# A change to a kernel

A Trainium2 kernel in raw Bass. Each change is traced through the code before it is run; then its result is given, and at the end why.

## The inputs

The reference program's inputs, by name, type and shape:

~~~text
L0_attn_x: float32 [4, 1024, 128]
L0_attn_w_q: float32 [128, 128]
L0_attn_w_k: float32 [128, 128]
L0_attn_w_v: float32 [128, 128]
L0_ffn_wg: float32 [128, 8]
L0_ffn_W: float32 [8, 128, 128]
L0_ffn_b: float32 [8, 128]
L1_attn_Wu: float32 [128, 128]
L1_attn_bu: float32 [128]
L1_attn_Wv: float32 [128, 128]
L1_attn_bv: float32 [128]
L1_attn_W1: float32 [64, 64]
L1_attn_b1: float32 [64]
L1_attn_W2: float32 [64, 64]
L1_attn_b2: float32 [64]
L1_attn_W3: float32 [64, 128]
L1_attn_b3: float32 [128]
L1_attn_Wo: float32 [128, 128]
L1_attn_bo: float32 [128]
L1_ffn_Wg: float32 [128, 8]
L1_ffn_W1: float32 [8, 128, 256]
L1_ffn_b1: float32 [8, 256]
L1_ffn_W2: float32 [8, 256, 128]
L1_ffn_b2: float32 [8, 128]
~~~

## The kernel

This version passes the check below. Parts that the changes do not touch are left out, as marked.

~~~python
from contextlib import ExitStack
import numpy as np
import concourse.bass as bass
from concourse import mybir
F32 = mybir.dt.float32
BF16 = mybir.dt.bfloat16
I32 = mybir.dt.int32
ALU = mybir.AluOpType
ACT = mybir.ActivationFunctionType
X = mybir.AxisListType.X
P = 128
D = 128
B, L = 4, 1024
T = B * L
NT = T // P
J = L // P
# ... lines 17 to 22 left out
UNROLL = 8
# ... lines 24 to 27 left out
KS = (0, 4, 2, 10, 1, 9, 5, 13)
NC = len(KS)
# ... lines 30 to 33 left out
HALF = 2
W = (B // HALF) * D
# ... lines 36 to 47 left out
def dft_matrices():
    t = np.arange(P)
    fw = np.zeros((NC, 4, P, P))
    iv = np.zeros((NC, 4, P, P))
# ... lines 52 to 92 left out
def constants():
    c = np.zeros((P, NCONST), np.float32)
    p = np.arange(P)
    put = lambda name, v: c.__setitem__((slice(None), slice(*CONST[name])), np.broadcast_to(v, (P, CONST[name][1] - CONST[name][0])))
    put("ident", np.eye(P))
    put("before", (p[:, None] < p[None, :]))
    put("mask", np.where(p[None, :] > p[:, None], -1e38, 0.0))
    e = np.arange(E)
    put("rank", np.repeat(E - e, NT))
    put("e_cap", np.repeat(e * CAP, NT))
    put("carry", np.tile(np.arange(NT) > 0, E))
    t = np.arange(L, dtype=np.float32).reshape(J, P).T
    put("decay", 0.5 * np.exp(np.float32(-0.01) * t))
    put("minus_half", -0.5)
    put("tile_no", np.repeat(np.arange(TILES1), E))
    token = np.arange(T).reshape(NT, P).T
    c = c.view(np.int32)
    for name, v in (("token", token), ("token2", 2 * token), ("token2b", 2 * token + 1)):
        c[:, slice(*CONST[name])] = v
    return c.view(np.float32)
R0_REL, R0_OH, R0_CUM = 2, 6, 11
R1_REL, R1_M2, R1_OH, R1_CUM = 17, 22, 27, 33
RAD_F = 22
N_FILL = (TILES0 + TILES1 + NT) // 8
N_L1W = 2 + E + 4
# ... lines 118 to 124 stand in the diff
ADD_AT = 21
W1_RING = 4
RING = (16, 12)
POOL_SUMS = (2, 5)
LAYER_TURNS = 16 * TILES0 // RING[0]
def turn(l, n):
    return 16 * (n // RING[l] + 1) + l * LAYER_TURNS
def projections_at(n):
    at = {1: [(0, 1)]}
    for b in range(1, B):
        at[J * b - 4] = [(b, 0)]
# ... lines 136 to 152 stand in the diff
            return ([("yt", 4 * h + k)] if k < 4 else []) + ([("wo", 4 * h + k - 1)] if k else [])
    return []
def two_layer_kernel(nc, x_in, cst_in, rope_in, fw_in, iv_in, pe_in, wqk_in, wvg_in, w0_in, b0_in,
                     fsmall_in, wv_in, wu_in, wg1_in, bvuo_in, wo_in,
                      w1_in, b1_in, w2_in, b2_in, out):
    ctx = ExitStack()
    with ctx:
        def sb(name, shape, dt=F32):
            return ctx.enter_context(nc.sbuf_tensor(name, shape, dt))
        def ps(name, shape):
            return ctx.enter_context(nc.psum_tensor(name, shape, F32))
        def sem(name):
            return ctx.enter_context(nc.semaphore(name))
        slots0 = nc.dram_tensor("slots0", (SLOTS0, ROWW), F32, kind="Internal").ap()
        slots1 = nc.dram_tensor("slots1", (SLOTS1, ROWW), F32, kind="Internal").ap()
        moe0 = nc.dram_tensor("moe0", (T, D), F32, kind="Internal").ap()
        moe1 = nc.dram_tensor("moe1", (2 * T, D), F32, kind="Internal").ap()
        xres = sb("xres", [P, NT, D])
        row = sb("row", [P, NT, ROWW])
        xT = sb("xT", [P, T])
        cst = sb("cst", [P, NCONST])
        identb = sb("identb", [P, P], BF16)
        beforeb = sb("beforeb", [P, P], BF16)
        maskb = sb("maskb", [P, P], BF16)
        onesb = sb("onesb", [P, P], BF16)
# ... lines 178 to 188 left out
        mats = sb("mats", [P, NC, 4, P])
        hspec = sb("hspec", [P, NC, 2, D])
# ... lines 191 to 197 left out
        ys = sb("ys", [P, UNROLL, D])
        xsT = sb("xsT", [P, 2, P])
        hT = sb("hT", [P, 2, 2, P])
# ... lines 201 to 203 left out
        xsT0 = [hT[:, :, :, :].rearrange("p n f q -> p (n f q)"), late[:, 0:GROUP * P]]
# ... lines 205 to 242 left out
        negmax = part(NT)
        rsum = part(NT)
        rrec = part(NT)
        y0 = part(J * D, "p (j d) -> p j d", d=D)
        qk = [part(2 * L, "p (a m) -> p a m", a=2) for _ in range(2)]
        rtmp = part(2 * 512, "p (a m) -> p a m", a=2)
        prob = [part(L) for _ in range(2)]
        pT = [part(L, "p (j q) -> p j q", q=P) for _ in range(2)]
        hx, ht = (w1[:, :, :].rearrange("p e h -> p (e h)")[:, n * L:(n + 1) * L] for n in range(2))
        hg, pe_sb = (w2[:, :, :].rearrange("p e h -> p (e h)")[:, n * L:(n + 1) * L] for n in range(2))
        fw_small = w1r[:, :, :].rearrange("p n h -> p (n h)")[:, 0:2 * FO + D + 2]
        filt_v, filt_spec = ys, hspec
        filt_pm = hx.rearrange("p (a j w) -> p a j w", a=2, w=D)
        filt_ej = ht[:, 0:4 * D].rearrange("p (s x w) -> p s x w", s=2, w=D)
        filt_uv = hg[:, 0:4 * D].rearrange("p (s a w) -> p s a w", s=2, w=D)
        f1w, f2w = fw_small[0:FO, 0:FO], fw_small[0:FO, FO:2 * FO]
        f3w = fw_small[0:FO + 1, 2 * FO:2 * FO + D]
        f1b, f2b = fw_small[0:FO, 2 * FO + D:2 * FO + D + 1], fw_small[0:FO, 2 * FO + D + 1:2 * FO + D + 2]
        place[0] = 0
        uu = part(NT * D, "p (i d) -> p i d", d=D)
        vv = [part(J * W, "p (j w) -> p j w", w=W) for _ in range(HALF)]
        spec0 = part(NC * 2 * W)
        spec = [a.rearrange("p (c a w) -> p c a w", a=2, w=W) for a in (spec0, xT[:, :])]
        yT = spec0
        moe_back = [a[:, n * 1024:(n + 1) * 1024].rearrange("p (i k d) -> p i k d", k=2, d=D)
# ... lines 268 to 274 stand in the diff
        w0_rows = w0[:, :, :].rearrange("p e d -> p (e d)")[:, 0:4 * ROWW].rearrange("p (n w) -> p n w", w=ROWW)
        row_slots = [[xs[:, m, :] for m in range(UNROLL)] + [a[:, m, :] for m in range(RING[l] - UNROLL)]
                     for l, a in enumerate((w1r_rows, w0_rows))]
        S = [ps(f"psS{n}", [P, 2, 512]) for n in range(2)]
        TP = [ps(f"psT{n}", [P, 512]) for n in range(2)]
        O = [ps(f"psO{n}", [P, 512]) for n in range(2)]
        SB = [S[0][:, 0, :], S[0][:, 1, :], S[1][:, 0, :], S[1][:, 1, :]]
        TO = [TP[0][:, :], TP[1][:, :], O[0][:, :], O[1][:, :]]
        def col(name, shape=None, **kw):
            a = cst[:, CONST[name][0]:CONST[name][1]]
            return a.rearrange(shape, **kw) if shape else a
        def ei(a):
            return a[:, :, :].rearrange("p e i -> p i e")
        def flat(a):
            return a[:, :, :].rearrange("p e i -> p (e i)")
        def over_e(a):
            return a[:, :].unsqueeze(1).to_broadcast([P, E, NT])
        ident = col("ident")
        x_loaded = [sem(f"x_loaded{g}") for g in range(B)]
        cst_loaded = sem("cst_loaded")
        w_a_loaded = sem("w_a_loaded")
        filt_loaded = sem("filt_loaded")
        fw_loaded = sem("fw_loaded")
        rope_loaded = sem("rope_loaded")
        moe0_w_loaded = sem("moe0_w_loaded")
        l1_w_loaded = sem("l1_w_loaded")
        b2_loaded = sem("b2_loaded")
        iv_loaded = [sem(f"iv_loaded{c}") for c in range(NC)]
# ... lines 303 to 329 left out
        hspec_done = sem("hspec_done")
        rt = sem("rt")
# ... lines 332 to 355 left out
        e_h = sem("e_h")
# ... lines 357 to 362 left out
        uv_taken = sem("uv_taken")
# ... lines 364 to 369 left out
        rad = sem("rad")
        x_full = sem("x_full")
        pmul = sem("pmul")
        x_free = sem("x_free")
        y_ready = sem("y_ready")
        b_full = sem("b_full")
        b_free = sem("b_free")
        conv_done = sem("conv_done")
        yt_full = sem("yt_full")
        yt_free = sem("yt_free")
        wo_full = sem("wo_full")
        wo_done = sem("wo_done")
        back_loaded = [sem(f"back_loaded{n}") for n in range(NT // 4)]
        gated2 = sem("gated2")
        out_a = sem("out_a")
        out_ready = sem("out_ready")
        pool_gated = sem("pool_gated")
        pool_added = sem("pool_added")
        out_ready_pool = sem("out_ready_pool")
        stored = sem("stored")
        T_USES, O_USES = [], []
        for n in range(NT):
            T_USES += [("p", n, c) for c in range((n % J + 4) // 4)]
            if n == FILT_RADIX_AT - 1:
                T_USES += [("h", 0), ("h", 1)]
            if n in (FILT_DFT_AT, FILT_DFT_AT + 1):
                T_USES += [("f", 2 * (n - FILT_DFT_AT) + u) for u in range(2)]
            if n:
                O_USES.append(("o", n - 1))
# ... lines 399 to 405 stand in the diff
        O_USES += [("o", NT - 1), ("g", B - 1)]
        T_AT = {use: u for u, use in enumerate(T_USES)}
        O_AT = {use: u for u, use in enumerate(O_USES)}
        SECOND = [n for n in range(NT) if n % J >= 4]
        def t_bank(*use):
            return TP[T_AT[use] % 2]
        def o_bank(*use):
            return O[O_AT[use] % 2]
        def pt_full_at(n, c):
            return sum(use[0] == "p" for use in T_USES[:T_AT[("p", n, c)] + 1])
        def wait_emptied(eng, uses, u):
            if u < 2:
                return
            kind, n, *c = uses[u - 2]
            if kind == "p":
                eng.wait_ge(*((pt_dve, SECOND.index(n) + 1) if c[0] else (pt_act, n + 1)))
            else:
                if kind == "t":
                    n += 2 * B
# ... lines 425 to 431 stand in the diff
            C_USES.append(("wo", 4 * h + 3))
        C_AT = {use: u for u, use in enumerate(C_USES)}
        def c_bank(*use):
            return SB[2 + C_AT[use] % 2]
        def wait_c_emptied(eng, *use):
            if C_AT[use] >= 2:
                kind, n = C_USES[C_AT[use] - 2]
                eng.wait_ge({"inv": b_free, "yt": yt_free, "wo": wo_done}[kind], n + 1)
        S_USES = [("pr", 0), ("pr", 1), ("s", 0)]
        for n in range(NT):
            for b, h in projections_at(n):
                S_USES += [("pr", 4 * b + 2 * h + u) for u in range(2)]
            if n + 1 < NT:
                S_USES.append(("s", n + 1))
        LAST_S, seen = {}, {}
        for use in S_USES:
            slot = use[1] % 2 if use[0] == "s" else (use[1] + 1) % 2
            LAST_S[use] = seen.get(slot)
            seen[slot] = use
        def wait_sent_back(eng, l, n):
            eng.wait_ge(sent_back[n % RING[l]], turn(l, n))
        def wait_hidden(eng, n):
            eng.wait_ge(e_hd if n % 2 else e_ha, n // 2 + 1)
        def radix_forward(eng, steps, count, v, a, pm_, ej_, uv_):
# ... lines 456 to 520 left out
        def _(sp):
            xv = x_in.rearrange("b (j p) d -> b p j d", p=P)
            for g in range(B):
                sp.dma_start(xres[:, J * g:J * (g + 1), :], xv[g]).then_inc(x_loaded[g], 16)
                if g == 0:
                    sp.dma_start(cst[:, :], cst_in).then_inc(cst_loaded, 16)
                    sp.dma_start(wvg, wvg_in).then_inc(w_a_loaded, 16)
            sp.dma_start(mats[:, :, :, :], fw_in).then_inc(fw_loaded, 16)
            sp.dma_start(wqk, wqk_in).then_inc(rope_loaded, 16)
            sp.dma_start(rope, rope_in).then_inc(rope_loaded, 16)
            sp.dma_start(w0[:, :, :], w0_in).then_inc(moe0_w_loaded, 16)
            sp.dma_start(y0.rearrange("p j d -> p (j d)"), b0_in.rearrange("e d -> (e d)").partition_broadcast(P)).then_inc(moe0_w_loaded, 16)
            sp.dma_start(b2[:, :, :].rearrange("p e d -> p (e d)"), b2_in.rearrange("e d -> (e d)").partition_broadcast(P)).then_inc(b2_loaded, 16)
            sp.dma_start(bias[:, :], bvuo_in.partition_broadcast(P)).then_inc(b2_loaded, 16)
            sp.wait_ge(fill_ready, 2)
            for dst, n in ((slots0, TILES0), (slots1, TILES1)):
                for i in range(0, n, 8):
                    sp.dma_start(dst[i * P:(i + 8) * P, :].rearrange("(i p) w -> p i w", p=P),
                                 xs[:, :, :]).then_inc(prefilled, 16)
            for i in range(0, NT, 8):
                sp.dma_start(moe0[i * P:(i + 8) * P, :].rearrange("(i p) w -> p i w", p=P),
                             xs[:, :, 0:D]).then_inc(prefilled, 16)
            def expert_rows(l, src, n_tiles):
                for m, slot in enumerate(row_slots[l]):
                    sp.dma_start(slot, src[m * P:(m + 1) * P, :]).then_inc(xs_loaded[m], 16)
                with sp.Fori(1, n_tiles // RING[l]) as it:
                    for m, slot in enumerate(row_slots[l]):
                        sp.wait_ge(sent_back[m], it * 16 + l * LAYER_TURNS)
                        n = it * RING[l] + m
                        sp.dma_start(slot, src[bass.ds(n * P, P), :]).then_inc(xs_loaded[m], 16)
            sp.wait_ge(rad_f, RAD_F)
            for a, b in ((w1[:, :, 0:H1], w1_in.rearrange("e d h -> d e h")), (w1[:, :, H1:H1 + 2], b1_in),
                         (w2[:, :, :].rearrange("p e (f o) -> p e f o", f=2), w2_in.rearrange("e (f p) o -> p e f o", p=P)),
                         (wv[:, :], wv_in), (wu[:, :], wu_in), (wg1[:, :], wg1_in), (wo[:, :], wo_in)):
                for e in (range(E) if b.ndim == 4 else [None]):
                    sp.dma_start(a if e is None else a[:, e], b if e is None else b[:, e]).then_inc(l1_w_loaded, 16)
            sp.wait_ge(prefilled, 16 * N_FILL)
            sp.wait_ge(sent0, 16 * NT)
            expert_rows(0, slots0, TILES0)
            for m in range(RING[0]):
                sp.wait_ge(sent_back[m], LAYER_TURNS)
            for g in range(B):
                if g:
# ... lines 564 to 570 stand in the diff
            expert_rows(1, slots1, TILES1)
            for m in range(RING[1]):
                sp.wait_ge(sent_back[m], LAYER_TURNS + 16 * (TILES1 // RING[1]))
            sp.wait_ge(wo_done, NT // 4)
            for q in range(NT // 4):
                sp.dma_start(moe_back[q], moe1[q * 1024:(q + 1) * 1024, :].rearrange(
                    "(i p k) d -> p i k d", p=P, k=2)).then_inc(back_loaded[q], 16)
            ov = out.rearrange("b (j p) d -> p (b j) d", p=P)
            for q in range(NT // 4):
                if q in POOL_SUMS:
                    sp.wait_ge(out_ready_pool, POOL_SUMS.index(q) + 1)
                else:
                    sp.wait_ge(out_ready, q - sum(r < q for r in POOL_SUMS) + 1)
                sp.dma_start(ov[:, 4 * q:4 * q + 4, :], xres[:, 4 * q:4 * q + 4, :]).then_inc(stored, 16)
            sp.wait_ge(stored, 16 * (NT // 4))
        @block.gpsimd
        def _(pool):
            pool.memset(xs[:, :, 0:D], 0.0).then_inc(fill_ready, 1)
            pool.memset(xs[:, :, D:ROWW].bitcast(I32), 1 << 24).then_inc(fill_ready, 1)
            pool.memset(onesb[:, :], 1.0).then_inc(ones_done, 1)
            pool.memset(ones8[:, :], 1.0).then_inc(ones_done, 1)
            pool.wait_ge(cst_loaded, 16)
            ids = row[:, :, D:ROWW].rearrange("p i w -> p (i w)").bitcast(I32)
            pool.tensor_copy(ids, col("token").bitcast(I32)).then_inc(ids_done, 1)
            def inverse_std(k, a=0, n=J):
                g = slice(J * (k % B) + a, J * (k % B) + a + n)
# ... lines 597 to 605 left out
            def send_back(l, n, dst, bound):
# ... lines 607 to 609 left out
                pool.indirect_dma_start(
                    dst[:, :], bass.IndirectOffsetOnAxis(ap=row_slots[l][m][:, D:ROWW].bitcast(I32), axis=0),
                    ys[:, n % UNROLL, :], None, bounds_check=bound, oob_is_err=False).then_inc(sent_back[m], 16)
# ... lines 613 to 641 left out
            for g in range(B):
                tiles = slice(J * g, J * g + J)
                if g < B - 1:
# ... lines 645 to 651 left out
                else:
                    inverse_std(B + g, 0, J // 2)
                    inverse_std(B + g, J // 2, J // 2)
                    break
                inverse_std(B + g)
                pool.wait_ge(rstd_done, J * (B + g + 1))
# ... lines 658 to 686 left out
        def _(act):
# ... lines 688 to 690 left out
            for o, name in ((identb, "ident"), (beforeb, "before"), (maskb, "mask")):
                act.activation(o[:, :], col(name), ACT.Copy).then_inc(casts_done, 1)
            def take_transposes(k0):
                for u in range(2):
                    act.wait_ge(tr_full, k0 + u + 1)
                    act.activation(xT[:, 512 * ((k0 + u) % 8):512 * ((k0 + u) % 8) + 512], TP[u][:, :],
                                   ACT.Copy).then_inc(tr_free, 1)
            def take_values(g):
                take_transposes(2 * g)
                for u in range(4):
# ... lines 701 to 704 left out
                    act.activation(vsb[:, i:i + 2, :], pv[:, :, 0:D], ACT.Copy)
                    act.activation(lg[:, :, i:i + 2].rearrange("p e i -> p i e"), pv[:, :, D:VGW],
                                   ACT.Copy).then_inc(vg_free, 1)
# ... lines 708 to 719 left out
            for g in range(B):
                take_values(g)
            filter_layer(1)
            act.wait_ge(rt, R0_REL)
            act.activation(flat(expl), flat(rel), ACT.Exp).then_inc(rt_exp, 1)
            filter_tanh(1)
            def filter_values():
                act.wait_ge(f_full, 3)
                for j in range(J):
                    act.activation(filt_v[:, j, :], t_bank("h", j // 4)[:, (j % 4) * D:(j % 4) * D + D], ACT.Copy,
                                   scale=col("decay")[:, j:j + 1]).then_inc(filt_v_done, 1)
            def filter_spectrum(u):
                act.wait_ge(fs_full, u + 1)
                act.activation(hspec[:, 2 * u:2 * u + 2, :, :].rearrange("p c a d -> p (c a d)"),
                               t_bank("f", u)[:, :], ACT.Copy).then_inc(fs_free, 1)
            def filter_class0():
                act.wait_ge(fs_free, 4)
                for a in range(2):
                    act.activation(hspec0[:, a, :, :], hspec[:, 0, a, :].unsqueeze(1).to_broadcast([P, 2, D]),
                                   ACT.Copy).then_inc(hspec_done, 1)
                act.wait_ge(hspec_done, 2)
                act.activation(hspec0[0:1, 1, :, :], hspec0[0:1, 1, :, :], ACT.Copy, scale=0.0).then_inc(hspec_done, 1)
                act.activation(hspec0[0:1, 0, 1, :], hspec[0:1, 0, 1, :], ACT.Copy).then_inc(hspec_done, 1)
            def split_bias(k):
# ... lines 744 to 746 left out
                act.activation(biasb[PARTS[k], :], bias[PARTS[k], :], ACT.Copy).then_inc(split_done, 1)
# ... lines 748 to 756 left out
            def take_pt(n):
# ... lines 758 to 761 left out
                act.activation(pT[n % 2][:, 0:k, :].rearrange("p j q -> p (j q)"), t_bank("p", n, 0)[:, 0:k * P],
                               ACT.Copy).then_inc(pt_act, 1)
            def norm_rows(g, third):
                act.wait_ge(nbias_done, g + 1)
                for i in range(J * g + 3 * third, J * g + min(3 * third + 3, J)):
                    act.activation(row[:, i, 0:D], xres[:, i, :], ACT.Identity, bias=nbias[:, i:i + 1],
                                   scale=rstd[:, i:i + 1]).then_inc(xn_done, 1)
            def take_gates(g):
                for u in (2 * g, 2 * g + 1):
                    act.wait_ge(tr_full, 2 * B + u + 1)
                    act.activation(xT[:, 512 * u:512 * u + 512], t_bank("t", u)[:, :], ACT.Copy).then_inc(tr_free, 1)
                act.wait_ge(g_full, g + 1)
                act.activation(lg[:, :, J * g:J * g + J].rearrange("p e i -> p i e"),
                               o_bank("g", g)[:, 0:J * E].rearrange("p (i e) -> p i e", e=E), ACT.Copy).then_inc(lg1_done, 1)
            exp_rows(0)
            for n in range(NT):
                take_pt(n)
                if n + 1 < NT:
                    exp_rows(n + 1)
                if n == FILT_RADIX_AT - 1:
                    filter_values()
                if n in (FILT_DFT_AT, FILT_DFT_AT + 1):
                    for u in range(2):
                        filter_spectrum(2 * (n - FILT_DFT_AT) + u)
                if n == FILT_DFT_AT + 2:
                    filter_class0()
                if 0 <= n - SPLIT_AT < 2 * len(PARTS) and (n - SPLIT_AT) % 2 == 0:
                    split_bias((n - SPLIT_AT) // 2)
# ... lines 790 to 796 stand in the diff
                        act.wait_ge(e_y[0], e - 1)
                    act.activation(xsT0[e % 2], t_bank("x", e)[:, :], ACT.Copy).then_inc(e_xT[0], 1)
            def take_projection(u):
                act.wait_ge(uvg_full, u + 1)
                q = u % 8
                b, j = divmod(4 * q, J)
                o = vv[b // 2][:, j:j + 4, (b % 2) * D:(b % 2 + 1) * D] if u < 8 else uu[:, 4 * q:4 * q + 4, :]
                act.activation(o, SB[u % 4].rearrange("p (t d) -> p t d", d=D), ACT.Copy).then_inc(uv_taken, 1)
            take_projection(0)
            take_projection(1)
            take_gates(B - 1)
            take_projection(2)
            act.wait_ge(rt, R1_REL)
            act.activation(flat(expl), flat(rel), ACT.Exp).then_inc(rt_exp, 1)
            take_projection(3)
            act.wait_ge(rt, R1_M2)
            act.activation(em2[:, :], m2[:, :], ACT.Exp).then_inc(rt_exp, 1)
            for u in range(4, 16):
                take_projection(u)
# ... lines 816 to 826 stand in the diff
                if n >= W1_RING:
                    act.wait_ge(e_h, n - W1_RING + 1)
                    wait_hidden(act, n - W1_RING)
                act.activation(w1r[:, n % W1_RING, :], w1[:, bass.ds(e, 1), :].rearrange("p e h -> p (e h)"),
                               ACT.Copy).then_inc(e_w1, 1)
            def take_rows(n):
                act.wait_ge(e_t[1], n + 1)
                if n >= 2:
                    act.wait_ge(e_h, n - 1)
                act.activation(xsT[:, n % 2, :], TP[n % 2][:, 0:P], ACT.Copy).then_inc(e_xT[1], 1)
            def hidden(n):
                act.wait_ge(e_h, n + 1)
                if n >= 2:
                    act.wait_ge(e_y[1], n - 1)
                for f in range(2):
                    last = act.activation(hT[:, n % 2, f, :], S[0][:, n % 2, f * P:(f + 1) * P], ACT.Relu,
# ... lines 843 to 848 stand in the diff
                if 0 <= n + 2 < TILES1:
                    take_rows(n + 2)
                if 0 <= n + 1 < TILES1 and n % 2:
                    hidden(n + 1)
                for kind, k in conv_pe_at(n):
                    if kind == "inv":
                        take_inverse(k)
                    if kind == "yt":
                        take_y(k)
            for q in range(NT // 4):
                act.wait_ge(back_loaded[q], 16)
                for t in range(4):
                    i = 4 * q + t
                    last = act.activation(moe_back[q][:, t, 1, :], moe_back[q][:, t, 1, :], ACT.Copy,
                                          scale=gate2[:, i:i + 1])
                last.then_inc(gated2, 1)
        @block.tensor
        def _(pe):
            def mm(o, lhsT, rhs, start=True, stop=True):
                return pe.matmul(o, lhsT, rhs, start=start, stop=stop)
            def transpose_tokens(k):
                for u in range(2):
                    n = 2 * k + u
                    if n >= 2:
                        pe.wait_ge(tr_free, n - 1)
                    for q in range(4):
                        i = 4 * (n % 8) + q
                        pe.wait_ge(xn_done, NT * (k // B) + i + 1)
# ... lines 877 to 888 left out
            def routing_counts(k):
                pe.wait_ge(rt, (R0_OH, R1_OH)[k])
                if k:
                    pe.wait_ge(lg1_done, B)
# ... lines 893 to 910 left out
            def dft(o, a, c, s):
                for n in range(2):
                    mm(o[n], mats[:, c, 2 * n, :], a[:, 0, :], stop=False)
                    last = mm(o[n], mats[:, c, 2 * n + 1, :], a[:, 1, :], start=False)
                last.then_inc(s, 1) if s else None
            def filter_spectrum(u):
                pe.wait_ge(fw_loaded, 16)
                pe.wait_ge(rad_f, RAD_F)
                wait_emptied(pe, T_USES, T_AT[("f", u)])
                for c in (2 * u, 2 * u + 1):
                    o = t_bank("f", u)[:, 256 * (c % 2):256 * (c % 2) + 256].rearrange("p (a w) -> p a w", a=2)
                    dft([o[:, 0, :], o[:, 1, :]], filt_spec[:, c, :, :], c, fs_full if c % 2 else None)
# ... lines 923 to 957 left out
            def weigh_values(n):
# ... lines 959 to 961 left out
                for j in range(i + 1):
                    if j == 4:
                        pe.wait_ge(pt_dve, SECOND.index(n) + 1)
                    last = mm(o_bank("o", n)[:, 0:D], pT[n % 2][:, j, :], vsb[:, b * J + j, :], start=j == 0, stop=j == i)
                last.then_inc(o_full, 1)
            def gates(g):
                for u in (2 * g, 2 * g + 1):
                    wait_emptied(pe, T_USES, T_AT[("t", u)])
                    for q in range(4):
                        pe.wait_ge(xn_done, NT + 4 * u + q + 1)
                        last = pe.transpose(t_bank("t", u)[:, q * P:(q + 1) * P], row[:, 4 * u + q, 0:D], ident)
                    last.then_inc(tr_full, 1)
                pe.wait_ge(l1_w_loaded, 16 * N_L1W)
                wait_emptied(pe, O_USES, O_AT[("g", g)])
                for i in range(J * g, J * g + J):
                    pe.wait_ge(tr_free, 2 * B + i // 4 + 1)
                    last = mm(o_bank("g", g)[:, (i % J) * E:(i % J) * E + E], xT[:, i * P:(i + 1) * P], wg1[:, :])
                last.then_inc(g_full, 1)
# ... lines 980 to 986 left out
            def expert0_out(e):
# ... lines 988 to 990 left out
                for t in range(GROUP):
                    last = mm(o_bank("y", e)[:, t * D:(t + 1) * D], xsT0[e % 2][:, t * P:(t + 1) * P], w0[:, e, :])
# ... lines 993 to 997 left out
            for g in range(B):
                transpose_tokens(g)
                values_and_gates(g)
            pe.wait_ge(casts_done, 3)
            pe.wait_ge(ones_done, 2)
            filter_layer(1)
            pe.wait_ge(vg_free, 16)
            routing_counts(0)
            pe.wait_ge(rope_loaded, 32)
            pe.wait_ge(f_act, 4)
            project(0, 0)
            pe.wait_ge(rt, R0_CUM)
            scores(0)
            for n in range(NT):
                for b, h in projections_at(n):
                    project(b, h)
                if n + 1 < NT:
                    scores(n + 1)
                transpose_probs(n)
                if n == FILT_RADIX_AT - 1:
                    filter_layer(2)
                if n in (FILT_DFT_AT, FILT_DFT_AT + 1):
                    for u in range(2):
                        filter_spectrum(2 * (n - FILT_DFT_AT) + u)
                if n:
                    weigh_values(n - 1)
                for e in expert0_at(n):
                    expert0_rows(e)
# ... lines 1026 to 1032 stand in the diff
                    pe.wait_ge(uv_taken, u - 3)
                o = SB[u % 4]
                for t in range(4):
                    i = 4 * (u % 8) + t
                    mm(o[:, t * D:(t + 1) * D], pickb[0:96, :], biasb[0:96, (BV_AT, BU_AT)[u // 8]:(BV_AT, BU_AT)[u // 8] + D],
                       stop=False)
                    last = mm(o[:, t * D:(t + 1) * D], xT[:, i * P:(i + 1) * P], (wv, wu)[u // 8][:, :], start=False)
                last.then_inc(uvg_full, 1)
            pe.wait_ge(exp_done, NT)
            pe.wait_ge(split_done, len(PARTS))
            pe.wait_ge(pick_done, 4)
            for u in range(4):
                project_vu(u)
            gates(B - 1)
            routing_counts(1)
            for u in range(4, 16):
# ... lines 1049 to 1080 stand in the diff
                wait_c_emptied(pe, "yt", q)
                for t in range(4):
                    b, j = divmod(4 * q + t, J)
                    last = pe.transpose(c_bank("yt", q)[:, t * P:(t + 1) * P],
                                        vv[b // 2][:, j, (b % 2) * D:(b % 2 + 1) * D], ident)
                last.then_inc(yt_full, 1)
            def project_y(q):
                pe.wait_ge(yt_free, q + 1)
                wait_c_emptied(pe, "wo", q)
                for t in range(4):
                    i = 4 * q + t
                    o = c_bank("wo", q)[:, t * D:(t + 1) * D]
                    mm(o, pickb[0:96, :], biasb[0:96, BO_AT:BO_AT + D], stop=False)
                    last = mm(o, yT[:, i * P:(i + 1) * P], wo[:, :], start=False)
                last.then_inc(wo_full, 1)
            def expert_rows(n):
                pe.wait_ge(xs_loaded[n % RING[1]], turn(1, n))
                if n >= 2:
                    pe.wait_ge(e_xT[1], n - 1)
                pe.transpose(TP[n % 2][:, 0:P], row_slots[1][n % RING[1]][:, 0:D], ident).then_inc(e_t[1], 1)
            def expert_hidden(n):
                pe.wait_ge(e_xT[1], n + 1)
                pe.wait_ge(e_w1, n + 1)
                if n >= 2:
                    wait_hidden(pe, n - 2)
# ... lines 1106 to 1117 left out
            for n in range(-2, TILES1):
# ... lines 1119 to 1124 left out
                for kind, k in conv_pe_at(n):
                    {"inv": inverse, "yt": transpose_y, "wo": project_y}[kind](k)
        @block.vector
        def _(dve):
            tt, stt, ts = dve.tensor_tensor, dve.scalar_tensor_tensor, dve.tensor_scalar
            def norm_stats(k):
                g = k % B
                if k < B:
# ... lines 1133 to 1138 left out
            def norm_rows(k, a=0, n=J):
                g = k % B
# ... lines 1141 to 1144 left out
            def norms(k0):
                norm_stats(k0)
                for k in range(k0 + 1, k0 + B):
                    norm_stats(k)
                    norm_rows(k - 1)
                norm_rows(k0 + B - 1)
            n_rt = [0]
            def rstep(ins):
                ins.then_inc(rt, 1)
                n_rt[0] += 1
                dve.wait_ge(rt, n_rt[0])
# ... lines 1156 to 1170 left out
            n_rad = [0]
            def did(ins):
                ins.then_inc(rad, 1)
                n_rad[0] += 1
                return n_rad[0]
            def after(step):
                dve.wait_ge(rad, step)
            def radix_inverse(a, v):
                p_, m_ = pm[:, 0], pm[:, 1]
                v01_45 = v.rearrange("p (s h x) w -> p s h x w", s=2, h=2)[:, :, 0]
                did(tt(ej[:, :, 0], a[:, 4], a[:, 5], ALU.add))
                yield
                s2 = did(tt(uv[:, :, 0], a[:, 6], a[:, 7], ALU.add))
# ... lines 1184 to 1199 left out
                did(stt(ej[:, 0, 1], a[:, 5, 1], TAU, a[:, 5, 0], ALU.mult, ALU.add))
                yield
                did(stt(ej[:, 1, 1], a[:, 5, 0], -TAU, a[:, 5, 1], ALU.mult, ALU.add))
                yield
                did(stt(uv[:, 0, 1], a[:, 7, 0], -TAU, a[:, 7, 1], ALU.mult, ALU.add))
                yield
                s12 = did(stt(uv[:, 1, 1], a[:, 7, 1], -TAU, a[:, 7, 0], ALU.mult, ALU.subtract))
# ... lines 1207 to 1212 left out
                did(tt(v01_45, ej[:, :, :], uv[:, :, :], ALU.add))
                yield
                s16 = did(tt(ej[:, :, :], ej[:, :, :], uv[:, :, :], ALU.subtract))
# ... lines 1216 to 1225 left out
                s21 = did(tt(m_[:, 3], m_[:, 3], ej[:, 0, 1], ALU.add))
                yield
                did(stt(m_[:, 2], ej[:, 0, 0], RC, m_[:, 2], ALU.mult, ALU.add))
                yield
                s23 = did(stt(p_[:, 2:4], ej[:, 1], RC, p_[:, 2:4], ALU.mult, ALU.add))
# ... lines 1231 to 1235 left out
                did(tt(ej[:, 0], p_[:, 0:2], m_[:, 0:2], ALU.add))
                yield
                s26 = did(tt(ej[:, 1], p_[:, 0:2], m_[:, 0:2], ALU.subtract))
# ... lines 1239 to 1244 left out
                did(tt(v01_45, v01_45, ej[:, :, :], ALU.add))
                after(n_rad[0])
# ... lines 1247 to 1305 left out
            def expert0_bias(e):
# ... lines 1307 to 1310 left out
                tt(ys[:, GROUP * (e % 2):GROUP * (e % 2 + 1), :], o_bank("y", e)[:, :].rearrange("p (t d) -> p t d", d=D),
                   y0[:, e, :].unsqueeze(1).to_broadcast([P, GROUP, D]), ALU.add).then_inc(e_ys[0], 1)
            def add_experts(i):
                g, j = divmod(i, J)
# ... lines 1315 to 1325 left out
            filter_radix = radix_forward(dve, rad_f, [0], filt_v, filt_spec, filt_pm, filt_ej, filt_uv)
            row_max(0)
            for n in range(NT):
# ... lines 1329 to 1339 left out
                if FILT_RADIX_AT <= n < FILT_DFT_AT:
                    for _ in range(RAD_F // (FILT_DFT_AT - FILT_RADIX_AT) + 1):
                        next(filter_radix, None)
# ... lines 1343 to 1349 left out
                if n >= ADD_AT and (n - ADD_AT) % 3 == 0 and (n - ADD_AT) // 3 < B - 1:
# ... lines 1351 to 1362 left out
                if n == NT - 1:
                    norm_rows(2 * B - 1, 0, J // 2)
# ... lines 1365 to 1371 left out
            norm_rows(2 * B - 1, J // 2, J // 2)
            dve.wait_ge(lg1_done, B)
# ... lines 1374 to 1377 left out
            rstep(tt(score[:, :, :], score[:, :, :], over_e(m2), ALU.subtract))
            rstep(stt(flat(score), flat(score), 0.0, col("rank"), ALU.is_ge, ALU.mult))
            rstep(dve.tensor_reduce(best[:, :], ei(score), X, ALU.max))
            rstep(tt(oh2[:, :, :], score[:, :, :], over_e(best), ALU.is_equal))
            rstep(tt(flat(ohb), flat(oh1), flat(oh2), ALU.add))
            assert n_rt[0] == R1_OH, n_rt
            dve.wait_ge(rt_exp, 3)
            inverse_sum(gate1)
            rstep(tt(gate2[:, :], em2[:, :], gate1[:, :], ALU.mult))
            earlier_tokens(1)
            assert n_rt[0] == R1_CUM, n_rt
            rstep(ts(cnt_i[:, :], cum[:, :, NT - 1], float(P - 1), None, ALU.add))
            rstep(ts(cnt_t[:, :], cnt_i[:, :], 7, None, ALU.arith_shift_right))
            rstep(dve.tensor_copy(ntile[:, :], cnt_t[:, :]))
            dve.wait_ge(ones_done, 2)
            rstep(dve.tensor_tensor_scan(ctile[:, :], ones8[:, :], ntile[:, :], 0.0, ALU.mult, ALU.add))
            rstep(tt(base[:, :], ctile[:, :], ntile[:, :], ALU.subtract))
            rstep(stt(score[:, :, :], base[:, :].unsqueeze(2).to_broadcast([P, E, NT]), float(P), score[:, :, :],
                      ALU.mult, ALU.add))
            for o, onehot, m in ((slot1, oh1, m1), (slot2, oh2, m2)):
                rstep(tt(flat(rel), flat(score), flat(onehot), ALU.mult))
                rstep(dve.tensor_reduce(m[:, :], ei(rel), X, ALU.add))
                dve.tensor_copy(o[:, :], m[:, :]).then_inc(slot1_ready, 1)
            rstep(tt(ecmp[:, :, :], ctile[0:1, :].unsqueeze(1).to_broadcast([1, TILES1, E]),
# ... lines 1402 to 1418 stand in the diff
                    h_ = hspec0[:, a, :, :].unsqueeze(2) if c == 0 else hspec[:, c, a, :].unsqueeze(1)
                    o_ = t_[a].rearrange("p a w -> p (a w)").rearrange(x_, **kw)
                    tt(o_, SB[u % 4].rearrange(x_, **kw), h_.to_broadcast(shape), ALU.mult).then_inc((pmul, x_free)[a], 1)
                dve.wait_ge(pmul, u + 1)
                dve.wait_ge(x_free, u + 1)
# ... lines 1424 to 1429 stand in the diff
                    dve.wait_ge(b_free, NC * (hf + 1))
                    yield from radix_inverse(spec[hf], vv[hf])
                    for b in range(2 * hf, 2 * hf + 2):
                        v_ = vv[hf][:, :, (b % 2) * D:(b % 2 + 1) * D]
                        tt(v_, v_, uu[:, J * b:J * b + J, :], ALU.mult).then_inc(conv_done, 1)
                        yield
            def add_y(q):
                dve.wait_ge(wo_full, q + 1)
                r_ = xres[:, 4 * q:4 * q + 4, :]
                tt(r_, c_bank("wo", q).rearrange("p (t d) -> p t d", d=D), r_, ALU.add).then_inc(wo_done, 1)
            def expert1_hidden(n):
                dve.wait_ge(e_h, n + 1)
                if n >= 2:
                    dve.wait_ge(e_y[1], n - 1)
                for f in range(2):
                    last = ts(hT[:, n % 2, f, :], S[0][:, n % 2, f * P:(f + 1) * P],
                              w1r[:, n % W1_RING, H1 + f:H1 + f + 1], 0.0, ALU.add, ALU.max)
                last.then_inc(e_hd, 1)
            def expert1_out(n):
                m = n % UNROLL
                e = dve.value_load(expert[0:1, n:n + 1], min_val=0, max_val=E - 1)
                if n >= UNROLL:
                    wait_sent_back(dve, 1, n - UNROLL)
                dve.wait_ge(e_y[1], n + 1)
                tt(ys[:, m, :], O[n % 2][:, 0:D], b2[:, bass.ds(e, 1), :].rearrange("p e d -> p (e d)"),
# ... lines 1455 to 1458 left out
            for n in range(-1, TILES1):
# ... lines 1460 to 1463 left out
                for _ in range(conv_dve_at(n)):
                    next(back)
# ... lines 1466 to 1468 left out
            assert next(back, None) is None
# ... lines 1470 to 1479 left out
def kernel(**inputs):
# ... lines 1481 to 1517 left out
    aps.append(nc.dram_tensor("out", (B, L, D), F32, kind="ExternalOutput").ap())
    two_layer_kernel(nc, *aps)
    return run_bass_kernel_spmd(nc, [arrays], core_ids=[0]).results[0]["out"]
~~~

## The check

Each version is built for the chip and then run in the instruction-level simulator with its race detector on. The run must end, and the outputs must be finite and agree with the reference within bounds. A version can fail by a data race, a semaphore race, a deadlock, NaN or inf, wrong values, a read of memory that it has not written, or a refusal by the build. The simulator fills memory that was never written with NaN and refuses most reads of bytes that still belong to an earlier tile.

## Change 1, to the kernel above

~~~diff
--- before.py
+++ after.py
@@ -118,7 +118,7 @@
 FILT_RADIX_AT, FILT_DFT_AT = 3, 6
 SPLIT_AT = 9
 ROWS_AT = 22
-GATES_AT = 25
+GATES_AT = (27, 30, 31)
 PARTS = (slice(0, 96), slice(32, 64), slice(64, 96), slice(64, 96))
 MOE0_FROM = 8
 GROUP = CAP // P
@@ -136,17 +136,19 @@
         at[J * b - 2] = [(b, 1)]
     return at.get(n, [])
 def gates_at(n):
-    return n in range(GATES_AT, GATES_AT + 3 * (B - 1), 3)
+    return n in GATES_AT
 def expert0_at(n):
     return [n - MOE0_FROM] if 0 <= n - MOE0_FROM < E else []
 BV_AT, BU_AT, BO_AT = 0, D, 2 * D
 NBIAS = 3 * D
+RADIX_PIECES = 3
+INV_BEFORE = 12
 N_BACK = 31
 def conv_dve_at(n):
     return 1 if 0 <= n < HALF * N_BACK else 0
 def conv_pe_at(n):
-    if 0 <= n < NC:
-        return [("inv", NC + n)]
+    if 0 <= n < 2 * NC - INV_BEFORE:
+        return [("inv", INV_BEFORE + n)]
     for h in range(HALF):
         k = n - (N_BACK * (h + 1) + 1)
         if 0 <= k <= 4:
@@ -268,7 +270,8 @@
                     for a in (spec0, xT) for n in range(4)]
         pmf = part(8 * W)
         pm = pmf.rearrange("p (a j w) -> p a j w", a=2, w=W)
-        prod = pmf.rearrange("p (n a w) -> p n a w", n=4, w=W)
+        prod = [[a.rearrange("p (a w) -> p a w", w=W) for a in pair] for pair in (
+            (ys[:, 0:4, :].rearrange("p m d -> p (m d)"), ys[:, 4:8, :].rearrange("p m d -> p (m d)")), xsT0)]
         ej = part(4 * W, "p (s x w) -> p s x w", s=2, w=W)
         uv = part(4 * W, "p (s a w) -> p s a w", s=2, w=W)
         w1r_rows = w1r[:, :, :].rearrange("p n h -> p (n h)").rearrange("p (n w) -> p n w", w=ROWW)
@@ -399,7 +402,7 @@
             T_USES += [("x", e) for e in expert0_at(n)]
             O_USES += [("y", e) for e in expert0_at(n - 1)]
             if gates_at(n):
-                g = (n - GATES_AT) // 3
+                g = GATES_AT.index(n)
                 T_USES += [("t", 2 * g), ("t", 2 * g + 1)]
                 O_USES.append(("g", g))
         T_USES += [("t", 2 * B - 2), ("t", 2 * B - 1)]
@@ -425,7 +428,7 @@
                 if kind == "h":
                     n = 4 * n + 3
                 eng.wait_ge({"h": filt_v_done, "x": e_xT[0], "f": fs_free, "t": tr_free, "g": lg1_done, "o": o_done, "y": e_ys[0]}[kind], n + 1)
-        C_USES = [("inv", v) for v in range(NC, 2 * NC)]
+        C_USES = [("inv", v) for v in range(INV_BEFORE, 2 * NC)]
         for h in range(HALF):
             for q in range(4 * h, 4 * h + 4):
                 C_USES += [("yt", q)] + ([("wo", q - 1)] if q > 4 * h else [])
@@ -564,7 +567,7 @@
                     sp.wait_ge(y0_used, J * g)
                 sp.dma_start(y0, moe0[g * L:(g + 1) * L, :].rearrange("(j p) d -> p j d", p=P)).then_inc(y0_loaded, 16)
             for c in range(NC):
-                sp.wait_ge(x_full, 2 * c + 2)
+                sp.wait_ge(x_full, NC + c + 1)
                 sp.dma_start(mats[:, c, :, :], iv_in[:, c * 4 * P:(c + 1) * 4 * P]).then_inc(iv_loaded[c], 16)
             for s in sent1:
                 sp.wait_ge(s, 16 * NT // 2)
@@ -790,7 +793,7 @@
                 if ROWS_AT <= n < ROWS_AT + 3 * (B - 1):
                     norm_rows(*divmod(n - ROWS_AT, 3))
                 if gates_at(n):
-                    take_gates((n - GATES_AT) // 3)
+                    take_gates(GATES_AT.index(n))
                 for e in expert0_at(n):
                     act.wait_ge(e_t[0], e + 1)
                     if e >= 2:
@@ -816,11 +819,11 @@
             def take_inverse(v):
                 act.wait_ge(b_full, v + 1)
                 act.activation(spec[v // NC][:, v % NC, :, :].rearrange("p a w -> p (a w)"),
-                               TO[v % 4] if v < NC else c_bank("inv", v), ACT.Copy).then_inc(b_free, 1)
+                               TO[v % 4] if v < INV_BEFORE else c_bank("inv", v), ACT.Copy).then_inc(b_free, 1)
             def take_y(q):
                 act.wait_ge(yt_full, q + 1)
                 act.activation(yT[:, 512 * q:512 * q + 512], c_bank("yt", q), ACT.Copy).then_inc(yt_free, 1)
-            for v in range(NC):
+            for v in range(INV_BEFORE):
                 take_inverse(v)
             def copy_w1(n):
                 e = act.value_load(expert[0:1, n:n + 1], min_val=0, max_val=E - 1)
@@ -843,6 +846,7 @@
                                           bias=w1r[:, n % W1_RING, H1 + f:H1 + f + 1])
                 last.then_inc(e_ha, 1)
             act.wait_ge(expert_ready, 1)
+            act.wait_ge(y_ready, 2 * NC)
             for n in range(-3, TILES1):
                 if n + 3 < TILES1:
                     copy_w1(n + 3)
@@ -1026,7 +1030,7 @@
                 for e in expert0_at(n - 1):
                     expert0_out(e)
                 if gates_at(n):
-                    gates((n - GATES_AT) // 3)
+                    gates(GATES_AT.index(n))
             weigh_values(NT - 1)
             def project_vu(u):
                 if u >= 4:
@@ -1049,32 +1053,32 @@
                 project_vu(u)
             pe.wait_ge(uv_taken, 16)
             def forward(u):
-                if u < 2:
-                    pe.wait_ge(rad, RAD_F * (u + 1))
+                if u % NC == 0:
+                    pe.wait_ge(rad, RAD_F * (u // NC + 1))
                 if u >= 4:
                     pe.wait_ge(x_free, u - 3)
-                dft([SB[u % 4][:, 0:W], SB[u % 4][:, W:2 * W]], spec[u % 2][:, u // 2, :, :], u // 2, x_full)
+                dft([SB[u % 4][:, 0:W], SB[u % 4][:, W:2 * W]], spec[u // NC][:, u % NC, :, :], u % NC, x_full)
             def inverse(v):
                 hf, c = divmod(v, NC)
-                pe.wait_ge(y_ready, 2 * c + hf + 1)
+                pe.wait_ge(y_ready, v + 1)
                 pe.wait_ge(iv_loaded[c], 16)
-                if v >= NC:
+                if v >= INV_BEFORE:
                     wait_c_emptied(pe, "inv", v)
                 elif v >= 4:
                     pe.wait_ge(b_free, v - 3)
-                o = TO[v % 4] if v < NC else c_bank("inv", v)
+                o = TO[v % 4] if v < INV_BEFORE else c_bank("inv", v)
                 dft([o[:, 0:W], o[:, W:2 * W]], spec[hf][:, c, :, :], c, b_full)
             LAG = 3
-            for c in range(NC + LAG):
-                if c < NC:
-                    forward(2 * c)
-                    forward(2 * c + 1)
-                if c == LAG:
-                    pe.wait_ge(rt, R1_CUM)
-                if c >= LAG:
-                    inverse(c - LAG)
+            for c in range(NC):
+                forward(c)
+            pe.wait_ge(rt, R1_CUM)
+            for v in range(INV_BEFORE + LAG):
+                if v < NC:
+                    forward(NC + v)
+                if v >= LAG:
+                    inverse(v - LAG)
             pe.wait_ge(x_free, 2 * NC)
-            pe.wait_ge(b_free, NC)
+            pe.wait_ge(b_free, INV_BEFORE)
             def transpose_y(q):
                 if q % 4 == 0:
                     pe.wait_ge(conv_done, 2 * (q // 4) + 2)
@@ -1402,17 +1406,12 @@
                      cst[0:1, CONST["tile_no"][0]:CONST["tile_no"][1]].rearrange("p (n e) -> p n e", e=E), ALU.is_le))
             rstep(dve.tensor_reduce(ecnt[:, :], ecmp[:, :, :], X, ALU.add))
             ts(expert[:, :], ecnt[:, :], float(E - 1), None, ALU.min).then_inc(expert_ready, 1)
-            for hf in range(HALF):
-                dve.wait_ge(uv_taken, 4 if hf == 0 else 16)
-                for _ in radix_forward(dve, rad, n_rad, vv[hf], spec[hf], pm, ej, uv):
-                    pass
-            dve.wait_ge(hspec_done, 4)
-            for u in range(2 * NC):
-                c, hf = divmod(u, 2)
+            def product(u):
+                hf, c = divmod(u, NC)
                 dve.wait_ge(x_full, u + 1)
                 if u >= 2:
                     dve.wait_ge(y_ready, u - 1)
-                t_ = [prod[:, 2 * (u % 2) + a] for a in range(2)]
+                t_ = prod[u % 2]
                 for a in range(2):
                     shape, x_ = ([P, 2, 2, D], "p (a b d) -> p a b d") if c == 0 else ([P, 4, D], "p (a d) -> p a d")
                     kw = dict(a=2, d=D) if c == 0 else dict(d=D)
@@ -1424,6 +1423,16 @@
                 y = spec[hf][:, c]
                 tt(y[:, 0], t_[0][:, 0], t_[1][:, 1], ALU.subtract)
                 tt(y[:, 1], t_[0][:, 1], t_[1][:, 0], ALU.add).then_inc(y_ready, 1)
+            dve.wait_ge(uv_taken, 4)
+            for _ in radix_forward(dve, rad, n_rad, vv[0], spec[0], pm, ej, uv):
+                pass
+            dve.wait_ge(hspec_done, 4)
+            dve.wait_ge(uv_taken, 16)
+            second = radix_forward(dve, rad, n_rad, vv[1], spec[1], pm, ej, uv)
+            for u in range(2 * NC):
+                product(u)
+                for _ in range(RADIX_PIECES):
+                    next(second, None)
             def convolution_back():
                 dve.wait_ge(y_ready, 2 * NC)
                 for hf in range(HALF):
~~~

### Trace

1. Hunks in order.
 - `GATES_AT` goes from 25, 28, 31 to (27, 30, 31), and `gates_at` becomes a membership test.
 - `RADIX_PIECES = 3` and `INV_BEFORE = 12` are new. `conv_pe_at` yields inverses 12..15 at n = 0..3.
 - `prod` leaves `pmf` for two halves of `ys` plus `xsT0` (`hT` and `late[:, 0:512]`).
 - `T_USES`/`O_USES` and the ACT and PE loops use `GATES_AT.index(n)`.
 - `C_USES` starts at inverse 12.
 - SP waits for `x_full` at `NC + c + 1` before overwriting `mats[:, c]`.
 - ACT takes 12 inverses ahead of the expert loop and gains `act.wait_ge(y_ready, 2 * NC)`.
 - PE renumbers the transforms half-major and splits its loop.
 - DVE interleaves `product(u)` with the second forward radix.

2. Gates, T banks. At n = 27, 27 % 8 = 3 gives one "p" chunk, so the sequence is p26, p27, t0, t1, p28/0, p28/1. t0 waits for p26 (`pt_act` 27) and t1 for p27. p28/0 waits for t0, that is `tr_free` 0+8+1 = 9, and p28/1 for `tr_free` 10. ACT raises these in `take_gates(0)` at n = 27, before `take_pt(28)`. At n = 30 the sequence is p30/0, p30/1, t2, t3, then p31/0, which waits for `tr_free` 11. ACT gives it at n = 30. At n = 31, t4 and t5 follow p31/0 and p31/1, and t6 and t7 follow them, as the final append expects.

3. Gates, O banks. The tail is o28, o29, g1, o30, g2, o31, g3. g1 waits for o28 and o30 waits for o29. g2 waits for g1 (`lg1_done` 2), o31 for o30, and g3 for g2 (`lg1_done` 3). ACT reaches `take_gates(1)` at n = 30 after `exp_rows(31)`. That needs `scores(31)`, which PE issues before `gates(1)`, so no cycle forms. Is the input ready? `norm_rows` for g = 0, 1, 2 ends at n = 24, 27, 30, and ACT runs it ahead of `take_gates` in the same iteration. PE waits for `xn_done`. Closed.

4. Shapes of `prod`. `ys[:, 0:4, :]` is 4·128 = 512 columns and `hT` is 2·2·128 = 512. `late[:, 0:GROUP * P]` receives a whole 512-column bank in layer 0, so it is 512 too. With W = 256 each becomes [P, 2, 256]. All are F32 SBUF as used and start at partition 0, so the products keep one PSUM input and one SBUF input, and the combining ops have two SBUF inputs in one quadrant. No space is added.

5. Could a layer-0 scatter still read `ys` when product(0) writes it? SP waits for every `sent_back[m]` at `LAYER_TURNS` before loading `y0` from `moe0` on `y0_loaded`. The body of `add_experts` is left out, but its sum needs that load, and the layer-1 routing that precedes the products on DVE depends on the sum. PE's reads of `xsT0` end before `e_y[0]`, which precedes `e_ys[0]` and the scatters. Closed by that chain.

6. Does `late[:, 0:512]` hold something live during the products? Its declaration and other names are left out. It is free during experts 0..E-1 (n from 8), but values such as `gate2` or `expert` would be written after that. The printed lines show no such alias, so this stays unproved rather than a finding.

7. Reuse within the products. product(u) writes `prod[u % 2]` after `y_ready` ≥ u-1, so product(2) needs 1, from the last op of product(0). product(15) needs 14. `pmul` and `x_free` at u+1 cover its own reads of `t_`. Sound.

8. Second radix. It uses `pm`, `ej`, `uv`, which `prod` no longer shares. It writes `spec[1]` = `xT`. PE's last reads of `xT` are in `project_vu`, covered by `dve.wait_ge(uv_taken, 16)`, which also covers `vv[1]`. It continues from `n_rad` = 22, and no other `did` runs between its pieces.

9. Does it deadlock if the radix is short at product(8)? product(8) waits for `x_full` 9, from forward(8), which waits for `rad` 44. After products 0..7 the generator has had 8·3 = 24 `next` calls. The filter copy gets 22//3+1 = 8 calls at each of n = 3, 4, 5, also 24, and its 22 steps must be out for the spectrum at n = 6. So 24 calls issue all 22 steps. The later 24 calls are harmless through `next(second, None)`.

10. PE forwards. forward(0) waits for `rad` 22. forward(4) waits for `x_free` 1, from product(0), which needs only `x_full` 1. forward(7) waits for `x_free` 4. forward(8) at v = 0 needs `x_free` 5. DVE supplies each without needing a later PE step. Numbering agrees with `hf, c = divmod(u, NC)` on DVE.

11. `mats`. Class c is read by forward(c) and forward(8+c). SP waits for `x_full` 9+c, which is forward(8+c) complete. inverse(0) at v = 3 needs iv 0, after forward(8) at v = 0. inverse(7) at v = 10 needs `x_full` 16, after forward(15) at v = 7. inverse(8) needs iv 0 and `y_ready` 9. Ordered, with no cycle.

12. Inverse banks. v = 0..11 go to `TO[v % 4]`, and v ≥ 4 waits for `b_free` v-3. inverse(11) needs 8. ACT takes from the same bank and waits for `b_full` v+1. The loop ends at v = 14 with inverse(11). The first use of TP/O follows `uv_taken` 16, after ACT's `take_gates(3)`, and `rt` ≥ `R1_CUM` for the counts. Layer 1 then uses TP, O and S[0] after `b_free` 12 and `x_free` 16.

13. Inverses 12..15 have `C_AT` 0..3 on SB[2] and SB[3]. 12 and 13 have no wait, but `x_free` 16 covers the forwards' use. 14 waits for `b_free` 13 and 15 for 14. yt 0 has `C_AT` 4 and waits for ("inv", 14), `b_free` 15. PE and ACT both walk `conv_pe_at`, so four inverses meet four takes. `convolution_back` needs `b_free` 8 at n = 0, already met, and 16 for half 1 near n = 31, long after n = 3.

14. Layer-1 writes over `prod`. ACT `hidden(0)` writes `hT[:, 0]`, product 15 reads `hT`, and the new `y_ready` 16 wait closes that. DVE's hidden tile 1 waits for `e_h` 2, which needs `e_xT[1]` from ACT after that wait. DVE writes `ys` after `e_y[1]` ≥ 1, which depends on the same ACT wait. product(15) needs forward(15), and PE before it needs nothing from ACT that comes after this wait. No cycle.

15. In-place spectra. product(u) overwrites `spec[hf][:, c]` after `x_full` u+1, inverse(v) reads it after `y_ready` v+1, and `take_inverse` overwrites after `b_full` v+1. `take_y` writes `yT` = `spec0` only after `conv_done`, so half 0 is consumed by then.

16. Weighing. No printed line gives a fault. The riskiest new access is the products' write into `xsT0`, above all `hT`, and `act.wait_ge(y_ready, 2 * NC)` closes the later overwrite. The residual doubt is an unseen alias of `late`. The forecast is a pass.

Verdict before the run: it passes the check (chance of passing: 80 in 100).

### Result

The version passed the check.

## Why change 1 passed

A near version failed with a data race:

~~~text
RaceCondition: Single-core race (core 0)
WRITE(hT) without proper synchronization with prior op READ(hT) which is DVE instruction #562, but this WRITE is only synchronized with DVE instructions through #561.
Prior Instruction I-8517 : DVE TensorTensor wait:S[x_free]>=16 out=[dt.float32@xT_set+3584:[[4096, 128], [1, 256]]] in=[dt.float32@hT_set:[[512, 128], [1, 256]], dt.float32@late_set+256:[[576, 128], [1, 256]]] op=AluOpType.subtract 
Current Instruction I-1832 : ACT Activation wait:S[e_h]>=1 out=[dt.float32@hT_set:[[512, 128], [1, 128]]] in=[dt.float32@psS0_set:[[1024, 128], [1, 128]], dt.float32@w1r_set+256:[[1032, 128], [1, 1]], 1, 0] func=ActivationFunctionType.Relu 
~~~

From that version to this one:

~~~diff
--- before.py
+++ after.py
@@ -847,4 +847,5 @@
                 last.then_inc(e_ha, 1)
             act.wait_ge(expert_ready, 1)
+            act.wait_ge(y_ready, 2 * NC)
             for n in range(-3, TILES1):
                 if n + 3 < TILES1:
~~~

The most fragile place is the end of the products. `prod[1]` is now `xsT0`, whose first half is `hT`, so `product(15)` reads `hT` in its last two DVE ops. ACT's `hidden(0)` then writes `hT[:, 0]`.

PE's `pe.wait_ge(x_free, 2 * NC)` covers only the two multiplies. The subtract and add come after `x_free` and `pmul` have been raised, so the `e_h` that ACT waits for says nothing about them.

In the near version the message names exactly this pair. The DVE subtract #562 waits on `x_free>=16`, writes `xT` at 3584 (7·512, class 7) and reads `hT` and `late`. The ACT Relu has only `e_h>=1` and is ordered through #561, likely the multiply that raises `x_free`.

The added `act.wait_ge(y_ready, 2 * NC)` waits for the sixteenth `y_ready`, raised by the add that follows the subtract on DVE. A Trainium skill page (PSUM) states that the VectorE queue is strict FIFO.

The wait cannot hang. ACT has already issued its 12 takes, and PE needs at most `b_free` 8 for `inverse(11)`. `product(15)` needs only `forward(15)`, issued at v = 7.

The deciding rule, from the code and the message, is that a semaphore raised by the multiplies does not cover later readers of the same scratch.

The trace in hindsight. The forecast was right. Step 14 decided it: it names `hidden(0)` writing `hT[:, 0]` against product 15's reads, closes it with the `y_ready` 16 wait and checks that wait for a hang. The near run confirms that hazard.



Step 5 rested on the left-out body of `add_experts` and on left-out expert code. Step 6 left other uses of `late` open. Step 9 inferred the number of generator pieces from the filter's 24 calls, since the radix body is left out.

The pass settles these three for the checker on this build; for the chip it settles nothing. The trace named no second fault.

To carry over. When scratch is moved onto a buffer that a later phase writes from another engine, find the last reader of the scratch and check that the writer's wait covers that reader, not just the earlier ops that filled the scratch.
